# A change to a kernel

A Trainium2 kernel in raw Bass. Each change is traced through the code before it is run; then its result is given, and at the end why.

## The inputs

From the reference program:

~~~python
kernel_name = 'mk_seq_postln_d1_jaxref_r8_28d36d'
~~~

The reference program's inputs, by name, type and shape:

~~~text
L0_attn_x: float32 [2, 2048, 128]
L0_attn_Wq: float32 [8, 128, 128]
L0_attn_bq: float32 [8, 128]
L0_attn_Wk: float32 [8, 128, 128]
L0_attn_bk: float32 [8, 128]
L0_attn_Wv: float32 [8, 128, 128]
L0_attn_bv: float32 [8, 128]
L0_attn_Wo: float32 [8, 128, 128]
L0_attn_bo: float32 [8, 128]
L0_attn_ln1_s: float32 [8, 128]
L0_attn_ln1_b: float32 [8, 128]
L0_attn_Wf1: float32 [8, 128, 512]
L0_attn_bf1: float32 [8, 512]
L0_attn_Wf2: float32 [8, 512, 128]
L0_attn_bf2: float32 [8, 128]
L0_attn_ln2_s: float32 [8, 128]
L0_attn_ln2_b: float32 [8, 128]
L0_ffn_router_w: float32 [4, 128]
L0_ffn_rn_g: float32 [128]
L0_ffn_rn_b: float32 [128]
L0_ffn_w1: float32 [4, 128, 256]
L0_ffn_ln_g: float32 [4, 256]
L0_ffn_ln_b: float32 [4, 256]
L0_ffn_w2: float32 [4, 256, 128]
L0_ffn_on_g: float32 [128]
L0_ffn_on_b: float32 [128]
~~~

## The kernel

This version passes the check below. Parts that the changes do not touch are left out, as marked.

~~~python
import itertools
from contextlib import ExitStack
import concourse.bass as bass
from concourse import mybir
P = 128
CH = 512
TILES = CH // P
LAYERS = 8
UNITS = 4 * LAYERS
FB = 4
NPAR = 9 + FB
BQ, BK, BV, BO, S1, B1, S2, B2, BF2, BF1 = range(10)
WCOLS = (4 + 2 * FB) * P
QKV = 3 * P
WO = QKV
WF1 = WO + P
WF2 = WF1 + FB * P
CHUNKS = 8
EXPERTS = 4
H = 256
HB = 2 * EXPERTS
EW = EXPERTS * H
EPS_LN = 1e-6
EPS_OUT = 1e-5
EPS_GATE = 1e-8
TE = TILES * EXPERTS
EPS_Z = 1e-6
ALU = mybir.AluOpType
ACT = mybir.ActivationFunctionType
F32 = mybir.dt.float32
F32R = mybir.dt.float32r
AX = mybir.AxisListType
GELU = ACT.Gelu_apprx_tanh
def build(nc, x_in, w_in, par_in, const_in, w1_in, w2_in, moe_in, row_in, bias_in, out):
    with ExitStack() as ctx:
        def sb(name, shape, dt=F32):
            return ctx.enter_context(nc.sbuf_tensor(name, shape, dt))
        def sem(name):
            return ctx.enter_context(nc.semaphore(name))
# ... lines 40 to 45 left out
        Q = sb("Q", [P, 8 * CH])
# ... lines 47 to 51 left out
        V = sb("V", [P, 2 * CH])
# ... lines 53 to 78 left out
        def raw_part(at, n):
            return wraw[:, at:at + n]
# ... lines 81 to 91 left out
        LOW_ROWS = slice(32, 64)
        SROWS = 32 + EXPERTS
# ... lines 94 to 104 left out
        def small(n):
            at[0] += n
            return rz[:, at[0] - n:at[0]]
# ... lines 108 to 138 left out
        R = [ctx.enter_context(nc.psum_tensor(f"R{n}", [P, CH], F32)) for n in range(3)]
        O = [ctx.enter_context(nc.psum_tensor(f"O{h}", [P, CH], F32)) for h in "ab"]
        CB = [ctx.enter_context(nc.psum_tensor(f"C{h}", [P, CH], F32)) for h in "ab"]
        SV = ctx.enter_context(nc.psum_tensor("SV", [P, CH], F32))
        WO_BANK = (CB[1], O[1])
        K_BANK = (R[0], R[2])
        Q_BANK = (O[0], R[0])
        V_BANK = R[1]
        HIDDEN = (O[0], R[2], R[0], R[1], R[0], R[1], R[0], R[1])
        CENTRED = ((CB[0], CB[1]), (CB[0], R[2]))
        C, L = CB[1], (SV, CB[0])
# ... lines 150 to 245 left out
        def upto(u, h):
            return 2 * u + h + 1
        def hid_upto(u, m):
            return 2 * FB * u + m + 1
        def after(engine, semaphore, n):
            if n > 0:
                engine.wait_ge(semaphore, n)
        def half(h):
            return slice(h * CH, (h + 1) * CH)
        def ring(u, h):
            c = 2 * (u % 2) + h
            return slice(c * CH, (c + 1) * CH)
        def chunk(u, h):
            c = 2 * (u % 4) + h
            return slice(c * CH, (c + 1) * CH)
        def param(l, j, table=par):
            return table[:, l * NPAR + j:l * NPAR + j + 1]
        def raw(l, at, n):
            return wraw[:, l * WCOLS + at:l * WCOLS + at + n]
# ... lines 265 to 272 left out
        def centred(which, u, h):
            return R[1] if (which, u, h) == (1, UNITS - 1, 1) else CENTRED[which][h]
        def run(step):
            for s in range(UNITS + 1):
                step(s, projected(s), s < UNITS, 0 < s <= UNITS, 2 <= s < UNITS + 2, s >= 3)
        MIXED = (O[1], L[1])
        GATE_STEPS = 19
        MOMENT_STEPS = 6
        def run_moe(step):
            step(0, 1, True, True, True, False)
            step(0, 2, True, True, True, True)
            for it in range(2):
                step(it, 3, True, True, True, True)
                step(it, 4, True, True, True, True)
            step(2, 3, False, True, True, True)
            step(2, 4, False, False, True, True)
            step(2, 5, False, False, False, True)
        def upto_chunk(it, k):
            return it * 2 + (k + 1)
        def tile(t, at=0):
            return slice(at + t * P, at + (t + 1) * P)
        def par_tile(k, t):
            return tile(t, k % 2 * CH)
        def par_tiles(k):
            return slice(k % 2 * TILES, (k % 2 + 1) * TILES)
        def by_tile(ap):
            return ap.rearrange("p (t e) -> p t e", t=TILES)
        def over_experts(ap):
            return ap.unsqueeze(2).to_broadcast([P, TILES, EXPERTS])
        def over_tiles(ap, n):
            return ap.unsqueeze(1).to_broadcast([P, TILES, n])
        block = ctx.enter_context(nc.Block())
        @block.sync
        def _(sp):
# ... lines 307 to 334 left out
            sp.dma_start(x0[:, :], x_in).then_inc(x0_loaded, 16)
            def step(it, k, enters, routes, mixes, ends):
                if ends:
                    c = bass.ds((it * 2 + (k - 2)) * TILES, TILES)
# ... lines 339 to 344 left out
        def _(act):
# ... lines 346 to 374 left out
            def exp_z(u):
                act.wait_ge(lnz_done, u + 1)
                nc.scalar.activation(rz[:, :], rz[:, :], ACT.Exp, scale=-1.0).then_inc(rz_done, 1)
# ... lines 378 to 418 left out
            def rows_of_std(it, k):
                n = upto_chunk(it, k)
                act.wait_ge(std_turned, n)
                act.wait_ge(zeros_set, 2)
                after(act, expert_mm, (n - 1) * HB)
                nc.scalar.activation(std_rows, L[0][0:SROWS, :], ACT.Copy).then_inc(std_rows_done, 1)
            def normalised(it, k):
                n = upto_chunk(it, k)
                act.wait_ge(rstd_done[0], n)
                act.wait_ge(minus_mean_done[0], n)
                act.wait_ge(zt_mm, n)
                if n <= 2:
                    act.wait_ge(y_done[1], upto(UNITS - 2, 1))
                after(act, xb_done, n - 2)
                after(act, square_done, (n - 2) * TE)
                for t in range(TILES):
                    nc.scalar.activation(xt[:, par_tile(k, t)], C[:, tile(t)], ACT.Identity,
                                         bias=minus_mean[0][:, t:t + 1],
                                         scale=rstd[0][:, t:t + 1]).then_inc(xt_done, 1)
            def high_x(it, k):
                n = upto_chunk(it, k)
                act.wait_ge(xe_mm, n)
                after(act, expert_mm, (n - 2) * HB)
                if n <= 2:
                    act.wait_ge(wf1_mm, hid_upto(UNITS - 2, 2 * FB - 1))
                nc.scalar.activation(xe_h[:, half(k % 2)], C[:, :], ACT.Copy).then_inc(xe_h_done, 1)
# ... lines 445 to 460 left out
            def norm_sum(it, k):
                n = upto_chunk(it, k)
                act.wait_ge(rstd_done[2], n)
                act.wait_ge(minus_mean_done[2], n)
                after(act, out_stored, 16 * (n - 1))
                for t in range(TILES):
                    nc.scalar.activation(result[:, par_tile(k, t)], mix[:, par_tile(k, t)], ACT.Identity,
                                         bias=minus_mean[2][:, t:t + 1],
                                         scale=rstd[2][:, t:t + 1]).then_inc(result_done, 1)
            def roots_of_hidden(it, k):
                n = upto_chunk(it, k)
                act.wait_ge(square_done, n * TE)
                act.wait_ge(moe_eps_set, 1)
                nc.scalar.activation(hid_var[:, :], hid_var[:, :], ACT.Ln, bias=moe_eps[:, :]).then_inc(hid_ln_done, 1)
                act.wait_ge(hid_ln_done, n)
                after(act, std_split, 3 * (n - 1))
                nc.scalar.activation(hid_std[:, 0:TE], hid_var[:, :], ACT.Exp, scale=0.5).then_inc(hid_std_done, 1)
                after(act, gate_step, (n - 1) * GATE_STEPS)
                nc.scalar.activation(hid_std[:, TE:2 * TE], hid_var[:, :], ACT.Exp, scale=-0.5).then_inc(hid_std_done, 1)
            def exp_logits(it, k):
                n = upto_chunk(it, k)
                act.wait_ge(gate_step, (n - 1) * GATE_STEPS + 4)
                nc.scalar.activation(exps[:, :], logits[:, :], ACT.Exp).then_inc(exps_done, 1)
            def step(s, p, attends, feeds, ends, closes):
                nc.scalar.preload_act_table_set("natural_log_exp_and_others")
                if closes:
                    log_var(1, s - 3, 1)
                    root(1, s - 3, 1)
                if p is not None:
                    exp_k(p, 0)
                if feeds:
                    log_var(0, s - 1, 0)
                if p is not None:
                    exp_q(p, 0)
                if feeds:
                    root(0, s - 1, 0)
                if p is not None:
                    relu_q(p, 0)
                if feeds:
                    log_var(0, s - 1, 1)
                if s == UNITS - 1:
                    prepare()
                if p is not None:
                    exp_k(p, 1)
                if attends and s % 2 == 1:
                    log_z(s)
                if ends:
                    square(1, s - 2, 0)
                if feeds:
                    root(0, s - 1, 1)
                if p is not None:
                    exp_q(p, 1)
                    relu_q(p, 1)
                if ends:
                    log_var(1, s - 2, 0)
                if attends and s % 2 == 0:
                    log_z(s)
                if attends and s % 2 == 1:
                    exp_z(s)
                if ends:
                    root(1, s - 2, 0)
                if attends and s % 2 == 0:
                    exp_z(s)
                nc.scalar.preload_act_table_set("gelu_apprx_tanh_and_others")
                if feeds:
                    gelu_hidden(s - 1, 0)
                if ends:
                    gelu_feed(s - 2, 1)
                if feeds:
                    gelu_hidden(s - 1, 1)
                    gelu_hidden(s - 1, 2)
                    gelu_hidden(s - 1, 3)
                if attends:
                    gelu_attend(s, 0)
                    gelu_attend(s, 1)
                if feeds:
                    gelu_hidden(s - 1, 4)
                if s == UNITS:
                    normalised(0, 0)
                if feeds:
                    gelu_hidden(s - 1, 5)
                    gelu_hidden(s - 1, 6)
                if s == UNITS:
                    high_x(0, 0)
                if ends:
                    square(1, s - 2, 1)
                if attends:
                    square(0, s, 0)
                    high_square(0, s, 0)
                if feeds:
                    gelu_hidden(s - 1, 7)
                if attends:
                    square(0, s, 1)
                if feeds:
                    gelu_feed(s - 1, 0)
                if s == UNITS:
                    gelu_feed(s - 1, 1)
                    normalised(0, 1)
                    high_x(0, 1)
            for u in range(2):
                for h in range(2):
                    exp_k(u, h)
                    exp_q(u, h)
                    relu_q(u, h)
            run(step)
            def last_layer_norms():
                u = UNITS - 1
                nc.scalar.preload_act_table_set("natural_log_exp_and_others")
                log_var(1, u - 1, 1)
                root(1, u - 1, 1)
                square(1, u, 0)
                square(1, u, 1)
                log_var(1, u, 0)
                root(1, u, 0)
                log_var(1, u, 1)
                root(1, u, 1)
                roots_of_hidden(0, 0)
                exp_logits(0, 0)
                rows_of_std(0, 0)
            last_layer_norms()
            def step(it, k, enters, routes, mixes, ends):
                for m in range(HB):
                    if mixes:
                        relu(it, k - 1, m)
                    if ends and m == 4:
                        norm_mix(it, k - 2)
                    if enters and m == 6:
                        normalised(it, k + 1)
                if routes:
                    roots_of_hidden(it, k)
                    exp_logits(it, k)
                if enters:
                    high_x(it, k + 1)
                if routes:
                    rows_of_std(it, k)
                if ends:
                    norm_sum(it, k - 2)
            run_moe(step)
        @block.tensor
        def _(pe):
            pe.wait_ge(consts_set, 4)
            def product(bank, w_h, w_l, a_h, a_l):
                nc.tensor.matmul(bank, w_h, a_h, start=True, stop=False)
                nc.tensor.matmul(bank, w_h, a_l, start=False, stop=False)
                return nc.tensor.matmul(bank, w_l, a_h, start=False, stop=True)
            def fill(n, w):
                for _ in range(n):
                    nc.tensor.matmul(SV[:, 0:QKV], cen[:, :], w[:, 0:QKV], start=True, stop=True)
            def project(s, u, h, which):
                l = u // 4
                if u < 4:
                    pe.wait_ge(first_low, upto(u, h))
                else:
                    pe.wait_ge(xl_done[1], upto(u - 4, h))
                pe.wait_ge(wqkv_set, l + 1)
                if which == "K":
                    j, bank = 1, K_BANK[h]
                    if h == 0 and s >= 2:
                        pe.wait_ge(hid_done, hid_upto(s - 2, 6))
                    elif h == 0:
                        after(pe, reluq_done, upto(u - 1, 1))
                    elif s >= 3:
                        pe.wait_ge(norm_done[1], upto(s - 3, 1))
                    else:
                        after(pe, K_done, upto(u - 1, 1))
                elif which == "Q":
                    j, bank = 0, Q_BANK[h]
                    if h == 1:
                        pe.wait_ge(K_done, upto(u, 0))
                    elif s >= 2:
                        pe.wait_ge(gelu_done[1], upto(s - 2, 0))
                    else:
                        after(pe, reluq_done, upto(u - 1, 0))
                else:
                    j, bank = 2, V_BANK
                    if h == 0 and s >= 2:
                        pe.wait_ge(hid_done, hid_upto(s - 2, 7))
                    else:
                        after(pe, KV_done, upto(u, h) - 1)
                w = slice(j * P, (j + 1) * P)
                product(bank[:, :], wqkv_h[l % 2][:, w], wqkv_l[l % 2][:, w], xr_h[:, ring(u, h)],
                        xr_l[:, ring(u, h)]).then_inc(kvq_mm, 1)
            def attend_out(s, h, p):
                pe.wait_ge(V_done, upto(s, h))
                if s == 0:
                    pe.wait_ge(wfirst_loaded, 16)
                if h == 0:
                    after(pe, norm_done[0], upto(s - 1, 1))
                elif s > 1:
                    pe.wait_ge(gelu_done[1], upto(s - 2, 1))
                elif s == 1:
                    pe.wait_ge(gelu_done[0], upto(0, 1))
                nc.tensor.matmul(WO_BANK[h][:, :], raw(s // 4, WO, P), V[:, half(h)], start=True,
                                 stop=True).then_inc(wo_mm, 1)
            def hidden(u, m, p):
                l, h, j = u // 4, m // FB, m % FB
                s = u + 1
                pe.wait_ge(xl_done[0], upto(u, h))
                pe.wait_ge(wf_set, l + 1)
                if m >= 4:
                    pe.wait_ge(hid_done, hid_upto(u, m - 2))
                elif m == 0:
                    if p is not None:
                        pe.wait_ge(reluq_done, upto(p, 0))
                    elif s == UNITS - 1:
                        pe.wait_ge(gram_set, 2)
                    else:
                        pe.wait_ge(gelu_done[1], upto(s - 2, 0))
                elif m == 1:
                    if p is not None:
                        pe.wait_ge(K_done, upto(p, 1))
                    elif s == UNITS - 1:
                        pe.wait_ge(router_b_set, 1)
                    elif s >= 3:
                        pe.wait_ge(norm_done[1], upto(s - 3, 1))
                    else:
                        pe.wait_ge(hid_done, hid_upto(u - 1, 1))
                elif p is not None:
                    pe.wait_ge((reluq_done, KV_done)[m - 2], upto(p, 1))
                elif s == UNITS - 1:
                    pe.wait_ge(prep_copied, m - 1)
                else:
                    pe.wait_ge(hid_done, hid_upto(u - 1, m + 4))
                w = slice(j * P, (j + 1) * P)
                product(HIDDEN[m][:, :], wf1_h[l % 2][:, w], wf1_l[l % 2][:, w], x1_h[:, ring(u, h)],
                        x1_l[:, ring(u, h)]).then_inc(wf1_mm, 1)
            def feed_out(u, m):
                h, j = m // FB, m % FB
                if j == 0 and h == 1 and u + 1 < UNITS:
                    pe.wait_ge(gelu_done[0], upto(u + 1, 1))
                elif j == 0 and h == 1:
                    pe.wait_ge(gelu_done[1], upto(u - 1, 1))
                pe.wait_ge(hid_done, hid_upto(u, m))
                mm = nc.tensor.matmul(O[h][:, :], raw(u // 4, WF2 + j * P, P), hid[:, m * CH:(m + 1) * CH],
                                      start=(j == 0), stop=(j == FB - 1))
                if j == FB - 1:
                    mm.then_inc(wf2_mm, 1)
            def centre(which, u, h):
                pe.wait_ge(yl_done[which], upto(u, h))
                if h == 0:
# ... lines 701 to 748 left out
            def turn_std(it, k):
                n = upto_chunk(it, k)
                pe.wait_ge(std_split, 3 * n)
                if n == 1:
                    pe.wait_ge(ln_done[1], 2 * UNITS)
                else:
                    pe.wait_ge(std_rows_done, n - 1)
                for t in range(TILES):
                    mm = nc.tensor.transpose(L[0][0:SROWS, tile(t)], std_parts[:, SROWS * t:SROWS * (t + 1)], ident)
                mm.then_inc(std_turned, 1)
            def turn_z(it, k):
                n = upto_chunk(it, k)
                pe.wait_ge(z_done, n)
                if n == 1:
                    pe.wait_ge(norm_done[0], 2 * UNITS)
                else:
                    pe.wait_ge(xe_l_done, n - 1)
                for t in range(TILES):
                    mm = nc.tensor.transpose(C[:, tile(t)], z[:, par_tile(k, t)], ident)
                mm.then_inc(zt_mm, 1)
            def turn_x(it, k):
                n = upto_chunk(it, k)
                pe.wait_ge(xt_done, n * TILES)
                for t in range(TILES):
                    mm = nc.tensor.transpose(C[:, tile(t)], xt[:, par_tile(k, t)], ident)
                mm.then_inc(xe_mm, 1)
            def expert_hidden(it, k, m):
                n = upto_chunk(it, k)
                last = (n - 1) * HB
                if m >= 3:
                    pe.wait_ge(relu_done, last + m - 2)
                elif n > 1:
                    pe.wait_ge(relu_done, last + (-1, 0, -2)[m])
                elif m == 0:
                    pe.wait_ge(hid_done, hid_upto(UNITS - 1, 6))
                else:
                    pe.wait_ge(norm_done[1], upto(UNITS - 1, 1))
                w = tile(m)
                c = half(k % 2)
                nc.tensor.matmul(R[m % 3][:, :], w1_h[:, w], xe_h[:, c], start=True, stop=False)
                nc.tensor.matmul(R[m % 3][:, :], w1_h[:, w], xe_l[:, c], start=False, stop=False)
                nc.tensor.matmul(R[m % 3][:, :], w1_l[:, w], xe_h[:, c], start=False, stop=False)
                pe.wait_ge(std_rows_done, n)
                nc.tensor.matmul(R[m % 3][:, :], b_all[m // 4][:, tile(m % 4)], std_all, start=False,
                                 stop=True).then_inc(expert_mm, 1)
            def route(it, k):
                n = upto_chunk(it, k)
                pe.wait_ge(xe_l_done, n)
                pe.wait_ge(square_done, n * TE)
                for t in range(TILES):
                    o = O[0][:, t * EXPERTS:(t + 1) * EXPERTS]
                    nc.tensor.matmul(o, xe_h[:, par_tile(k, t)], rw_h[:, :], start=True, stop=False)
                    nc.tensor.matmul(o, xe_l[:, par_tile(k, t)], rw_h[:, :], start=False, stop=False)
                    mm = nc.tensor.matmul(o, xe_h[:, par_tile(k, t)], rw_l[:, :], start=False, stop=True)
                mm.then_inc(router_mm, 1)
            def gram(it, k, t):
                n = upto_chunk(it, k)
                pe.wait_ge(xe_l_done, n)
                if t == 0 and n == 1:
                    pe.wait_ge(gelu_done[1], upto(UNITS - 1, 0))
                elif t == 0:
                    after(pe, gate_step, (n - 2) * GATE_STEPS + 1)
                else:
                    pe.wait_ge(square_done, (n - 1) * TE + t * EXPERTS)
                nc.tensor.matmul(O[0][:, :], xe_h[:, par_tile(k, t)], gram_h, start=True, stop=False)
                nc.tensor.matmul(O[0][:, :], xe_l[:, par_tile(k, t)], gram_h, start=False, stop=False)
                nc.tensor.matmul(O[0][:, :], xe_h[:, par_tile(k, t)], gram_l, start=False,
                                 stop=True).then_inc(gram_mm, 1)
            def expert_out(it, k, t):
                n = upto_chunk(it, k)
                pe.wait_ge(relu_done, n * HB)
                if n == 1 and t < 2:
                    pe.wait_ge((gelu_done[1], norm_done[1])[t], upto(UNITS - 1, 1))
                after(pe, mix_done, ((n - 1) * TILES + t - 1) * EXPERTS)
                for m in range(HB):
                    mm = nc.tensor.matmul(MIXED[t % 2][:, tile(m // 2)], hid[:, tile(t, m * CH)], w2[:, tile(m)],
                                          start=(m % 2 == 0), stop=(m % 2 == 1))
                mm.then_inc(expert_out_mm, 1)
# ... lines 827 to 830 left out
                    project(s, p, 0, "K")
                    project(s, p, 0, "Q")
                if s == UNITS - 1:
                    prepare_turned(s)
                if feeds:
                    variance(0, s - 1, 0)
                if s == UNITS - 1:
                    prepare_router(s)
                if ends:
                    feed_out(s - 2, 5)
                if p is not None:
                    project(s, p, 0, "V")
                if feeds:
                    variance(0, s - 1, 1)
                if p is not None:
                    project(s, p, 1, "K")
                if ends:
                    feed_out(s - 2, 6)
                    centre(1, s - 2, 0)
                if s == 0:
                    fill(15, wqkv_h[0])
                if p is not None:
                    project(s, p, 1, "Q")
                    project(s, p, 1, "V")
                if s == UNITS - 1:
                    prepare_gram(s)
                if ends:
                    variance(1, s - 2, 0)
                    feed_out(s - 2, 7)
                if s == 1:
                    pe.wait_ge(ln_done[0], upto(0, 1))
                    pe.wait_ge(wf_set, 1)
                    fill(14, wf1_h[0])
                if feeds:
                    hidden(s - 1, 0, p)
                    hidden(s - 1, 1, p)
                if s == UNITS:
                    turn_z(0, 0)
                if feeds:
                    hidden(s - 1, 2, p)
                    hidden(s - 1, 3, p)
                if s == 0:
                    fill(14, wqkv_h[0])
                if attends:
                    attend_out(s, 0, p)
                if feeds:
                    feed_out(s - 1, 0)
                if attends:
                    attend_out(s, 1, p)
                if feeds:
                    hidden(s - 1, 4, p)
                    feed_out(s - 1, 1)
                    hidden(s - 1, 5, p)
                    hidden(s - 1, 6, p)
                if s == UNITS:
                    turn_x(0, 0)
                if ends:
                    centre(1, s - 2, 1)
                if feeds:
                    hidden(s - 1, 7, p)
                if attends:
                    centre(0, s, 0)
                if feeds:
                    feed_out(s - 1, 2)
                if attends:
                    centre(0, s, 1)
                if feeds:
                    feed_out(s - 1, 3)
                if s == UNITS:
                    turn_z(0, 1)
                if ends:
                    variance(1, s - 2, 1)
                if s == UNITS:
                    feed_out(s - 1, 4)
                    feed_out(s - 1, 5)
                    feed_out(s - 1, 6)
                    feed_out(s - 1, 7)
                    turn_x(0, 1)
            for u in range(2):
                for h in range(2):
                    for which in "KQV":
                        project(-1, u, h, which)
            run(step)
            def last_layer_norms():
                u = UNITS - 1
                gram(0, 0, 0)
                centre(1, u, 0)
                gram(0, 0, 1)
                variance(1, u, 0)
                centre(1, u, 1)
                gram(0, 0, 2)
                variance(1, u, 1)
                gram(0, 0, 3)
                route(0, 0)
                turn_std(0, 0)
            pe.wait_ge(w1_set, 2)
            pe.wait_ge(rw_set, 2)
            pe.wait_ge(b_set, 4)
            pe.wait_ge(gram_set, 2)
            pe.wait_ge(zeros_set, 2)
            last_layer_norms()
            def step(it, k, enters, routes, mixes, ends):
                for m in range(HB):
                    if mixes:
                        expert_hidden(it, k - 1, m)
                    if routes and m % 2 == 0:
                        gram(it, k, m // 2)
                    if enters and m == 1:
                        turn_z(it, k + 1)
                if routes:
                    route(it, k)
                if enters:
                    turn_x(it, k + 1)
                if mixes:
                    expert_out(it, k - 1, 0)
                if routes:
                    turn_std(it, k)
                if mixes:
                    expert_out(it, k - 1, 1)
                    expert_out(it, k - 1, 2)
                    expert_out(it, k - 1, 3)
            run_moe(step)
        @block.vector
        def _(dve):
            nc.vector.memset(epsz[:, :], EPS_Z).then_inc(eps_set, 1)
            nc.vector.memset(eps_ln[:, :], EPS_LN).then_inc(eps_set, 1)
            nc.vector.memset(mean_all[:, :], 1.0 / P).then_inc(consts_set, 1)
            nc.vector.memset(mean_r[:, :].bitcast(F32), 1.0 / P).then_inc(consts_set, 1)
            def split_qkv_first():
                dve.wait_ge(wqkv_loaded, 16)
                nc.vector.tensor_copy(wqkv_h[0][:, :], raw(0, 0, QKV)).then_inc(wqkv_high, 1)
                dve.wait_ge(wqkv_high, 1)
                nc.vector.tensor_tensor(wqkv_l[0][:, :], raw(0, 0, QKV), wqkv_h[0][:, :].bitcast(F32),
                                        ALU.subtract).then_inc(wqkv_set, 1)
            def split_f_first():
                dve.wait_ge(wfirst_loaded, 16)
                nc.vector.tensor_copy(wf1_h[0][:, :], raw(0, WF1, FB * P)).then_inc(wf_high, 1)
                dve.wait_ge(wf_high, 1)
                nc.vector.tensor_tensor(wf1_l[0][:, :], raw(0, WF1, FB * P), wf1_h[0][:, :].bitcast(F32),
                                        ALU.subtract).then_inc(wf_set, 1)
            def split_first(c):
                u, h = c // 2, c % 2
                dve.wait_ge(x_loaded[c], 16)
                after(dve, kvq_mm, 3 * upto(u - 2, h))
                nc.vector.tensor_copy(xr_h[:, ring(u, h)], x[:, chunk(u, h)]).then_inc(first_high, 1)
            def min_k(u, h):
                n = upto(u, h)
                dve.wait_ge(expk_done, n)
                nc.vector.tensor_scalar(expk[:, half(h)], expk[:, half(h)], 1.0, None,
                                        ALU.min).then_inc(mink_done, 1)
            def make_k(u, h):
                c = 2 * (u % 4) + h
                dve.wait_ge(mink_done, upto(u, h))
                nc.vector.scalar_tensor_tensor(out=Kt[:, half(h)], in0=K_BANK[h][:, :], scalar=param(u // 4, BK, bias1),
                                               in1=expk[:, half(h)], op0=ALU.add, op1=ALU.max,
                                               accum_out=ksp[:, c:c + 1]).then_inc(K_done, 1)
            def k_by_v(u, h):
                n = upto(u, h)
                c = 2 * (u % 4) + h
                dve.wait_ge(kvq_mm, 3 * n)
                dve.wait_ge(K_done, n)
                nc.vector.scalar_tensor_tensor(out=Kt[:, half(h)], in0=V_BANK[:, :], scalar=param(u // 4, BV),
                                               in1=Kt[:, half(h)], op0=ALU.add, op1=ALU.mult,
                                               accum_out=kvp[:, c:c + 1]).then_inc(KV_done, 1)
            def sums(u):
                b = u % 4 // 2
                dve.wait_ge(KV_done, upto(u, 1))
                nc.vector.tensor_reduce(ks[:, b:b + 1], ksp[:, 4 * b:4 * b + 4], AX.X, ALU.add).then_inc(sums_done, 1)
                nc.vector.tensor_reduce(kv[:, b:b + 1], kvp[:, 4 * b:4 * b + 4], AX.X, ALU.add).then_inc(sums_done, 1)
            def min_q(u, h):
                dve.wait_ge(expq_done, upto(u, h))
                nc.vector.tensor_scalar(expq[:, half(h)], expq[:, half(h)], 1.0, 1.0, ALU.min,
                                        ALU.subtract).then_inc(minq_done, 1)
            def make_q(u, h):
                n = upto(u, h)
                dve.wait_ge(minq_done, n)
                dve.wait_ge(reluq_done, n)
                nc.vector.scalar_tensor_tensor(out=Q[:, chunk(u, h)], in0=expq[:, half(h)], scalar=1.0,
                                               in1=reluq[:, half(h)], op0=ALU.add,
                                               op1=ALU.add).then_inc(Q_done, 1)
            def attend(u, h):
                b = u % 4 // 2
                dve.wait_ge(rz_done, u + 1)
                dve.wait_ge(sums_done, 2 * (u // 2 + 1))
                after(dve, wo_mm, upto(u - 1, h))
                nc.vector.scalar_tensor_tensor(out=V[:, half(h)], in0=Q[:, chunk(u, h)], scalar=kv[:, b:b + 1],
                                               in1=rz[:, half(h)], op0=ALU.mult,
                                               op1=ALU.mult).then_inc(V_done, 1)
            def sum_y(which, u, h):
                g = y[which][:, half(h)]
                dve.wait_ge(gelu_done[which], upto(u, h))
                if which == 0 and u < 4:
                    nc.vector.tensor_tensor(g, g, x[:, chunk(u, h)], ALU.add).then_inc(y_done[0], 1)
                else:
                    t = (x[:, chunk(u, h)], x1[:, ring(u, h)])[which]
                    b = param(u // 4 - 1, B2) if which == 0 else param(u // 4, B1)
                    nc.vector.scalar_tensor_tensor(out=g, in0=t, scalar=b, in1=g, op0=ALU.add,
                                                   op1=ALU.add).then_inc(y_done[which], 1)
            def high_y(which, u, h):
                dve.wait_ge(y_done[which], upto(u, h))
                after(dve, *newer(which, u, h, centre_mm))
                nc.vector.tensor_copy(y_h[:, half(h)], y[which][:, half(h)]).then_inc(yh_done[which], 1)
            def low_y(which, u, h):
                dve.wait_ge(yh_done[which], upto(u, h))
                nc.vector.tensor_tensor(y_l[:, half(h)], y[which][:, half(h)], y_h[:, half(h)].bitcast(F32),
                                        ALU.subtract).then_inc(yl_done[which], 1)
            def high_square(which, u, h):
                assert which == h == 1
                dve.wait_ge(sq_done[1], upto(u, 1))
                after(dve, var_mm[1], upto(u - 1, 1))
                nc.vector.tensor_copy(sq_h[:, half(1)], y[1][:, half(1)]).then_inc(sqh_done[1], 1)
            def low_square(which, u, h):
                dve.wait_ge(sq_done[which], upto(u, h))
                dve.wait_ge(sqh_done[which], u + 1)
                nc.vector.tensor_tensor(sq_l[:, half(which)], y[which][:, half(h)], sq_h[:, half(which)].bitcast(F32),
                                        ALU.subtract).then_inc(sql_done[which], 1)
            def entered(which, u, h):
                return (x1[:, ring(u, h)], x[:, chunk(u, h)])[which]
            def normalise(which, u, h):
                t = entered(which, u, h)
                dve.wait_ge(rs_done[which], upto(u, h))
                nc.vector.scalar_tensor_tensor(out=t, in0=centred(which, u, h)[:, :], scalar=param(u // 4, (S1, S2)[which]),
                                               in1=rs[:, half(h)], op0=ALU.mult,
                                               op1=ALU.mult).then_inc(norm_done[which], 1)
            def high(which, u, h):
                t = entered(which, u, h)
                b = param(u // 4, (B1, B2)[which])
                dve.wait_ge(norm_done[which], upto(u, h))
                if which == 1 and u // 4 == LAYERS - 1:
                    nc.vector.tensor_scalar(t, t, b, None, ALU.add).then_inc(xf_done, 1)
                elif which == 1:
# ... lines 1062 to 1066 left out
            def low(which, u, h):
                if which == 1 and u // 4 == LAYERS - 1:
                    return
                high, low = ((x1_h, x1_l), (xr_h, xr_l))[which]
# ... lines 1071 to 1091 left out
            Z, MIX, SUM = range(3)
# ... lines 1093 to 1127 left out
            def stats_z(it, k):
                dve.wait_ge(zt_mm, upto_chunk(it, k))
                yield from statistics(Z, it, k, C)
            def scale_x(it, k):
                n = upto_chunk(it, k)
                dve.wait_ge(rstd_done[Z], n)
                dve.wait_ge(moments_step[Z], n * MOMENT_STEPS)
                nc.vector.scalar_tensor_tensor(out=minus_mean[Z], in0=mean[Z], scalar=-1.0,
                                               in1=rstd[Z], op0=ALU.mult,
                                               op1=ALU.mult).then_inc(minus_mean_done[Z], 1)
                nc.vector.tensor_tensor(x_var[:, par_tiles(k)], var[Z], rstd[Z][:, :], ALU.mult).then_inc(x_var_done, 1)
                yield
                dve.wait_ge(x_var_done, 3 * n - 2)
                nc.vector.tensor_tensor(x_var[:, par_tiles(k)], x_var[:, par_tiles(k)], rstd[Z][:, :], ALU.mult).then_inc(x_var_done, 1)
                yield
                dve.wait_ge(x_var_done, 3 * n - 1)
                nc.vector.tensor_scalar(x_var[:, par_tiles(k)], x_var[:, par_tiles(k)], EPS_OUT, None, ALU.add).then_inc(x_var_done, 1)
            def low_x(it, k):
                n = upto_chunk(it, k)
                c = half(k % 2)
                dve.wait_ge(xe_h_done, n)
                nc.vector.tensor_tensor(xe_l[:, c], C[:, :], xe_h[:, c].bitcast(F32), ALU.subtract).then_inc(xe_l_done, 1)
            def squares(it, k, t):
                n = upto_chunk(it, k)
                dve.wait_ge(gram_mm, (n - 1) * TILES + t + 1)
                if t == 0:
                    after(dve, hid_std_done, 2 * (n - 1))
                for e in range(EXPERTS):
                    i = t * EXPERTS + e
                    nc.vector.scalar_tensor_tensor(out=unused[:, tile(i % 8)], in0=O[0][:, tile(e)], scalar=1.0,
                                                   in1=xt[:, par_tile(k, t)], op0=ALU.mult, op1=ALU.mult,
                                                   accum_out=hid_var[:, i:i + 1]).then_inc(square_done, 1)
                    yield
            def split_std(it, k):
                n = upto_chunk(it, k)
                parts = std_parts.rearrange("p (t j e) -> p t j e", t=TILES, j=SROWS // EXPERTS)
                std = by_tile(hid_std[:, 0:TE])
                high = by_tile(std_h[:, :].bitcast(F32))
                dve.wait_ge(hid_std_done, 2 * n - 1)
                nc.vector.tensor_copy(std_h[:, :], hid_std[:, 0:TE]).then_inc(std_split, 1)
                dve.wait_ge(std_split, 3 * n - 2)
                if n == 1:
                    dve.wait_ge(zeros_set, 1)
                nc.vector.tensor_copy(parts[:, :, 0::8, :],
                                      high.unsqueeze(2).to_broadcast([P, TILES, 2, EXPERTS])).then_inc(std_split, 1)
                nc.vector.tensor_tensor(parts[:, :, 1, :], std, high, ALU.subtract).then_inc(std_split, 1)
            def gates(it, k):
# ... lines 1175 to 1177 left out
                def previous():
                    dve.wait_ge(gate_step, first + done[0])
# ... lines 1180 to 1249 left out
                assert done[0] == GATE_STEPS
            def mix_tile(it, k, t):
                n = upto_chunk(it, k)
                first = ((n - 1) * TILES + t) * EXPERTS
                dve.wait_ge(expert_out_mm, (n - 1) * TILES + t + 1)
                dve.wait_ge(gate_step, n * GATE_STEPS)
                for e in range(EXPERTS):
                    c = k % 2 * TE + t * EXPERTS + e
                    o = mix[:, par_tile(k, t)]
                    if e == 0:
                        nc.vector.tensor_scalar(o, MIXED[t % 2][:, tile(e)], gate[:, c:c + 1], None,
                                                ALU.mult).then_inc(mix_done, 1)
                    else:
                        dve.wait_ge(mix_done, first + e)
                        nc.vector.scalar_tensor_tensor(out=o, in0=MIXED[t % 2][:, tile(e)], scalar=gate[:, c:c + 1],
                                                       in1=o, op0=ALU.mult, op1=ALU.add).then_inc(mix_done, 1)
                    yield
# ... lines 1267 to 1269 left out
            def stats_sum(it, k):
                dve.wait_ge(sum_done, upto_chunk(it, k))
                yield from statistics(SUM, it, k, mix[:, half(k % 2)])
            def negate_mean(which, it, k):
                dve.wait_ge(rstd_done[which], upto_chunk(it, k))
                dve.wait_ge(moments_step[which], upto_chunk(it, k) * MOMENT_STEPS)
                nc.vector.scalar_tensor_tensor(out=minus_mean[which], in0=mean[which], scalar=-1.0, in1=rstd[which],
                                               op0=ALU.mult, op1=ALU.mult).then_inc(minus_mean_done[which], 1)
            def weave(*sequences):
                ended = object()
                left = list(sequences)
                while left:
                    left = [sequence for sequence in left if next(sequence, ended) is not ended]
            def step(s, p, attends, feeds, ends, closes):
# ... lines 1284 to 1301 left out
                if p is not None:
                    make_k(p, 1)
                    k_by_v(p, 1)
                if p is not None and p % 2 == 1:
                    sums(p)
                if feeds:
# ... lines 1308 to 1314 left out
                if feeds:
                    normalise(0, s - 1, 1)
                if attends and s % 2 == 1:
                    attend(s, 0)
                if feeds:
                    high(0, s - 1, 1)
                if attends and s % 2 == 0:
                    attend(s, 0)
                    attend(s, 1)
                if attends and s % 2 == 1:
                    attend(s, 1)
                if p is not None:
                    make_q(p, 0)
                if feeds:
                    low(0, s - 1, 1)
                if s == UNITS:
                    weave(stats_z(0, 0))
                    add_input(0, 1)
                if ends:
                    sum_y(1, s - 2, 1)
                    high_y(1, s - 2, 1)
                    normalise(1, s - 2, 0)
                    low_y(1, s - 2, 1)
                if s == UNITS:
                    weave(scale_x(0, 0))
                if attends:
                    sum_y(0, s, 0)
                    sum_y(0, s, 1)
                    high_y(0, s, 0)
                    low_y(0, s, 0)
                    high_y(0, s, 1)
                if p is not None:
                    min_q(p, 1)
                if ends:
                    high_square(1, s - 2, 1)
                if attends:
                    low_y(0, s, 1)
                if ends:
                    low_square(1, s - 2, 1)
                if attends:
                    low_square(0, s, 0)
                if ends:
                    high(1, s - 2, 0)
                if s == UNITS:
                    low_x(0, 0)
                    weave(stats_z(0, 1))
                if ends:
                    low(1, s - 2, 0)
                if feeds:
                    sum_y(1, s - 1, 0)
                    high_y(1, s - 1, 0)
                if p is not None:
                    make_q(p, 1)
                if feeds:
                    low_y(1, s - 1, 0)
                if s == UNITS:
                    weave(scale_x(0, 1))
                    sum_y(1, s - 1, 1)
                    high_y(1, s - 1, 1)
                    low_y(1, s - 1, 1)
                    low_x(0, 1)
            split_qkv_first()
            split_first(0)
            split_first(1)
            dve.wait_ge(par_loaded, 16)
            nc.vector.tensor_scalar(bias1[:, :], par[:, :], 1.0, None, ALU.add).then_inc(consts_set, 1)
            split_first(2)
            split_first(3)
            dve.wait_ge(consts_loaded, 32)
            nc.vector.tensor_copy(cen[:, :], consts[:, P:2 * P]).then_inc(consts_set, 1)
            dve.wait_ge(consts_set, 4)
            for u in range(2):
                for h in range(2):
                    min_k(u, h)
                    make_k(u, h)
                    k_by_v(u, h)
                    if u % 2 == 1 and h == 1:
                        sums(u)
                    min_q(u, h)
                    make_q(u, h)
                    split_first(2 * u + h + 4)
            split_f_first()
            run(step)
            def last_layer_norms():
                u = UNITS - 1
                weave(squares(0, 0, 0))
                normalise(1, u - 1, 1)
                high(1, u - 1, 1)
                weave(squares(0, 0, 1))
                high_square(1, u, 1)
                low_square(1, u, 1)
                weave(squares(0, 0, 2))
                normalise(1, u, 0)
                high(1, u, 0)
                weave(squares(0, 0, 3))
                normalise(1, u, 1)
                high(1, u, 1)
                gating = gates(0, 0)
                weave(itertools.islice(gating, 7))
                split_std(0, 0)
                weave(gating)
            last_layer_norms()
            def step(it, k, enters, routes, mixes, ends):
                none = iter(())
                gating = gates(it, k) if routes else none
                if enters:
                    add_input(it, k + 1)
                weave(squares(it, k, 0) if routes else none, stats_mix(it, k - 2) if ends else none)
                weave(squares(it, k, 1) if routes else none, stats_z(it, k + 1) if enters else none)
                if ends:
                    negate_mean(MIX, it, k - 2)
                weave(squares(it, k, 2) if routes else none, scale_x(it, k + 1) if enters else none)
                if routes:
                    weave(squares(it, k, 3))
                weave(itertools.islice(gating, 7))
                if routes:
                    split_std(it, k)
                if enters:
                    low_x(it, k + 1)
                weave(mix_tile(it, k - 1, 0) if mixes else none, itertools.islice(gating, 4))
                summing = stats_sum(it, k - 2) if ends else none
                weave(mix_tile(it, k - 1, 1) if mixes else none, itertools.islice(gating, 3), summing)
                weave(mix_tile(it, k - 1, 2) if mixes else none, gating)
                weave(mix_tile(it, k - 1, 3) if mixes else none)
                if ends:
                    negate_mean(SUM, it, k - 2)
            run_moe(step)
        @block.gpsimd
        def _(pool):
            nc.gpsimd.memset(moe_eps[:, :], EPS_OUT).then_inc(moe_eps_set, 1)
            nc.gpsimd.memset(mhalf[:, :], -0.5).then_inc(mhalf_set, 1)
            pool.wait_ge(mhalf_set, 1)
            def low_first(c):
                u, h = c // 2, c % 2
                pool.wait_ge(first_high, c + 1)
                nc.gpsimd.tensor_tensor(xr_l[:, ring(u, h)], x[:, chunk(u, h)], xr_h[:, ring(u, h)].bitcast(F32),
                                        ALU.subtract).then_inc(first_low, 1)
            def split_weights(l, part):
                if part == 0:
                    pool.wait_ge(wrest_loaded[l - 1], 16)
                    if l >= 2:
                        pool.wait_ge(kvq_mm, 3 * upto(4 * (l - 2) + 3, 1))
                    nc.gpsimd.tensor_copy(wqkv_h[l % 2][:, :], raw(l, 0, QKV)).then_inc(wqkv_high, 1)
                elif part == 1:
                    pool.wait_ge(wqkv_high, l + 1)
                    nc.gpsimd.tensor_tensor(wqkv_l[l % 2][:, :], raw(l, 0, QKV), wqkv_h[l % 2][:, :].bitcast(F32),
                                            ALU.subtract).then_inc(wqkv_set, 1)
                elif part == 2:
                    if l >= 2:
                        pool.wait_ge(wf1_mm, hid_upto(4 * (l - 2) + 3, 2 * FB - 1))
                    else:
                        pool.wait_ge(wf_high, 1)
                    nc.gpsimd.tensor_copy(wf1_h[l % 2][:, :], raw(l, WF1, FB * P)).then_inc(wf_high, 1)
                else:
                    pool.wait_ge(wf_high, l + 1)
                    nc.gpsimd.tensor_tensor(wf1_l[l % 2][:, :], raw(l, WF1, FB * P), wf1_h[l % 2][:, :].bitcast(F32),
                                            ALU.subtract).then_inc(wf_set, 1)
            def two_experts(w, n):
                return w[:, half(n)].rearrange("p (e h) -> p e h", e=2)
            def centre_w1(n):
                pool.wait_ge(prep, 3)
                nc.gpsimd.tensor_tensor(two_experts(w1c, n), two_experts(w1, n),
                                        w1_mean[:, 2 * n:2 * n + 2].unsqueeze(2).to_broadcast([P, 2, H]),
                                        ALU.subtract).then_inc(w1c_set, 1)
            def set_zeros_and_rn_b():
                pool.wait_ge(moe_loaded, 16 * 5)
                pool.wait_ge(on_loaded, 16)
                nc.gpsimd.memset(std_parts, 0.0).then_inc(zeros_set, 1)
                nc.gpsimd.tensor_copy(rn_b_all, moe_small[:, 1:2].to_broadcast([P, P])).then_inc(rn_b_set, 1)
            def split_rw():
                nc.gpsimd.tensor_copy(rw_h[:, :], rw).then_inc(rw_set, 1)
                pool.wait_ge(rw_set, 1)
                nc.gpsimd.tensor_tensor(rw_l[:, :], rw, rw_h[:, :].bitcast(F32), ALU.subtract).then_inc(rw_set, 1)
            def scale_w1(n):
                pool.wait_ge(w1c_set, 1 + n)
                nc.gpsimd.tensor_tensor(w1[:, half(n)], w1c[:, half(n)], g_all[:, half(n)],
                                        ALU.mult).then_inc(w1c_set, 1)
            def high_bias():
                pool.wait_ge(wf1_mm, hid_upto(4 * 6 + 3, 2 * FB - 1))
                for n in range(2):
                    nc.gpsimd.tensor_copy(b_all[n][:, :], b_raw[:, half(n)]).then_inc(b_set, 1)
            def low_bias(n):
                pool.wait_ge(b_set, 2 + n)
                nc.gpsimd.tensor_tensor(b_all[n][LOW_ROWS, :], b_raw[LOW_ROWS, half(n)],
                                        b_all[n][LOW_ROWS, :].bitcast(F32), ALU.subtract).then_inc(b_set, 1)
            def high_w1():
                pool.wait_ge(b_set, 4)
                pool.wait_ge(kvq_mm, 3 * upto(UNITS - 2, 1))
                pool.wait_ge(w1c_set, 4)
                nc.gpsimd.tensor_copy(w1_h, w1).then_inc(w1_set, 1)
            def low_w1():
                pool.wait_ge(w1_set, 1)
                nc.gpsimd.tensor_tensor(w1_l, w1, w1_h.bitcast(F32), ALU.subtract).then_inc(w1_set, 1)
                pool.wait_ge(kvq_mm, 3 * (2 * UNITS))
                nc.gpsimd.memset(std_all.bitcast(F32), 0.0).then_inc(zeros_set, 1)
            def step(s, p, attends, feeds, ends, closes):
                if 3 <= s < UNITS - 1:
                    pool.wait_ge(xl_done[1], upto(s - 3, 1))
                if s < UNITS - 4:
                    split_weights(s // 4 + 1, s % 4)
                if s == UNITS - 3:
                    high_bias()
                if s == UNITS - 2:
                    low_bias(1)
                if UNITS - 11 <= s < UNITS:
                    pool.wait_ge(xh_done[0], upto(s - 1, 0))
                if s in (UNITS - 11, UNITS - 10):
                    centre_w1(s - (UNITS - 11))
                if s == UNITS - 9:
                    set_zeros_and_rn_b()
                if s == UNITS - 8:
                    split_rw()
                if s in (UNITS - 7, UNITS - 6):
                    scale_w1(s - (UNITS - 7))
                if s == UNITS - 3:
                    low_bias(0)
                if s == UNITS - 2:
                    high_w1()
                if s == UNITS - 1:
                    low_w1()
            def to_minus_half(which, it, k):
                pool.wait_ge(var_eps_done[which], upto_chunk(it, k))
                nc.gpsimd.tensor_tensor(rstd[which][:, :], var_eps[which][:, :], mhalf[:, 0:TILES],
                                        ALU.pow).then_inc(rstd_done[which], 1)
            def x_to_minus_half(it, k):
                pool.wait_ge(x_var_done, 3 * upto_chunk(it, k))
                nc.gpsimd.tensor_tensor(x_rstd[:, par_tiles(k)], x_var[:, par_tiles(k)], mhalf[:, 0:TILES], ALU.pow).then_inc(x_rstd_done, 1)
# ... lines 1542 to 1559 left out
            x_to_minus_half(0, 0)
            def step(it, k, enters, routes, mixes, ends):
                if ends:
                    to_minus_half(1, it, k - 2)
                if mixes:
                    add_on_b(it, k - 1)
                if enters:
                    to_minus_half(0, it, k + 1)
                    x_to_minus_half(it, k + 1)
# ... lines 1569 to 1574 left out
def kernel(**inputs):
# ... lines 1576 to 1587 left out
    before = np.tril(np.ones((EXPERTS, EXPERTS)), -1)
# ... lines 1589 to 1603 left out
    args = [nc.dram_tensor(k + "_dram", v.shape, F32, kind="ExternalInput").ap() for k, v in arrays.items()]
    out = nc.dram_tensor("out_dram", (x.shape[1], P), F32, kind="ExternalOutput").ap()
# ... lines 1606 to 1609 left out
~~~

## The check

Each version is built for the chip and then run in the instruction-level simulator with its race detector on. The run must end, and the outputs must be finite and agree with the reference within bounds. A version can fail by a data race, a semaphore race, a deadlock, NaN or inf, wrong values, a read of memory that it has not written, or a refusal by the build. The simulator fills memory that was never written with NaN and refuses most reads of bytes that still belong to an earlier tile.

## Change 1, to the kernel above

~~~diff
--- before.py
+++ after.py
@@ -933,20 +933,21 @@
                 for m in range(HB):
                     if mixes:
                         expert_hidden(it, k - 1, m)
-                    if routes and m % 2 == 0:
-                        gram(it, k, m // 2)
+                    if routes and m in (0, 2, 4, 7):
+                        gram(it, k, (0, 2, 4, 7).index(m))
                     if enters and m == 1:
                         turn_z(it, k + 1)
-                if routes:
-                    route(it, k)
                 if enters:
                     turn_x(it, k + 1)
                 if mixes:
                     expert_out(it, k - 1, 0)
                 if routes:
+                    route(it, k)
+                if mixes:
+                    expert_out(it, k - 1, 1)
+                if routes:
                     turn_std(it, k)
                 if mixes:
-                    expert_out(it, k - 1, 1)
                     expert_out(it, k - 1, 2)
                     expert_out(it, k - 1, 3)
             run_moe(step)
@@ -1426,14 +1427,13 @@
                 weave(squares(it, k, 2) if routes else none, scale_x(it, k + 1) if enters else none)
                 if routes:
                     weave(squares(it, k, 3))
-                weave(itertools.islice(gating, 7))
+                if enters:
+                    low_x(it, k + 1)
                 if routes:
                     split_std(it, k)
-                if enters:
-                    low_x(it, k + 1)
-                weave(mix_tile(it, k - 1, 0) if mixes else none, itertools.islice(gating, 4))
+                weave(mix_tile(it, k - 1, 0) if mixes else none)
                 summing = stats_sum(it, k - 2) if ends else none
-                weave(mix_tile(it, k - 1, 1) if mixes else none, itertools.islice(gating, 3), summing)
+                weave(mix_tile(it, k - 1, 1) if mixes else none, itertools.islice(gating, 7), summing)
                 weave(mix_tile(it, k - 1, 2) if mixes else none, gating)
                 weave(mix_tile(it, k - 1, 3) if mixes else none)
                 if ends:
~~~

### Trace

1. The diff, in order.
 - PE `step` (MoE): `gram` for t=3 moves from m=6 to m=7. Bank O[0]; `gram_mm`.
 - PE `step`: `route` moves from before `turn_x` to after `expert_out(…, 0)`, and `expert_out(…, 1)` now precedes `turn_std`. Banks O[0], MIXED = (O[1], CB[0]), L[0] = SV; `router_mm`, `expert_out_mm`, `std_turned`.
 - DVE `step`: the standalone `weave(itertools.islice(gating, 7))` goes; `low_x(it, k + 1)` comes before `split_std`; `mix_tile` 0 runs without gating; the first seven gating pulls join `mix_tile` 1, and the rest join `mix_tile` 2. Semaphores `gate_step`, `xe_h_done`, `xe_l_done`, `std_split`, `mix_done`.
 - The ACT and Pool programs are untouched.

2. The gram index. `(0, 2, 4, 7).index(m)` gives t = 0, 1, 2, 3 at m = 0, 2, 4, 7, so every t is issued once and in order. For t=3 `gram` waits `square_done >= (n-1)*TE + 12`, with TE=16. DVE's `squares(…, 2)` supplies this before `squares(…, 3)`. The four `gram_mm` increments per chunk remain; this hunk closes.

3. Does the moved `route` overwrite O[0] while it is being read? It waits `square_done >= n*TE`, so all sixteen squares reading O[0] are complete. `expert_out` 0 and 1 write O[1] and CB[0], which are different banks. The next chunk's `gram` t=0 waits `gate_step >= (n-2)*19+1`. The reading gate line is left out, but the wait itself is unchanged.

4. Does PE circle on `expert_out(…, 0)` ahead of `route`? It needs `relu_done >= n*HB` for chunk k-1. ACT issues all eight `relu` calls at the start of its step, before `roots_of_hidden`. At (0,1), the previous chunk is n=1 and its `expert_hidden` calls come earlier on PE. `expert_out` 1 for n=1 waits `norm_done[1]`, produced in DVE's `last_layer_norms`. Neither wait needs this step's `route`. No cycle on PE alone.

5. DVE at the first MoE trip, `step(0, 1, True, True, True, False)`: n=2 for the routed chunk and n=3 for the entering one. `gating = gates(0, 1)` only creates a generator (`weave` advances it with `next`), so no gate instruction is issued yet. After `squares` 3 comes `low_x(0, 2)`:
 `dve.wait_ge(xe_h_done, n)` with n=3.
 `xe_h_done` is incremented in `high_x` only. Calls (0,0) and (0,1) in the last attention step bring it to 2. The third must be `high_x(0, 2)`.

6. Where is `high_x(0, 2)` on ACT? The unchanged MoE step reads: relu/`normalised` loop, then
 `roots_of_hidden(it, k)`, `exp_logits(it, k)`, and only then `high_x(it, k + 1)`.
 `exp_logits(0, 1)` has `act.wait_ge(gate_step, (n - 1) * GATE_STEPS + 4)`, which is 19+4 = 23. ScalarE's queue is strict FIFO by the Trainium skill's TensorE page, and this wait stands in ACT's own stream, so `high_x(0, 2)` cannot pass it.

7. Can `gate_step` reach 23 before `low_x(0, 2)` finishes? Chunk 0's gates in `last_layer_norms` bring it to 19 (`assert done[0] == GATE_STEPS`). The next gate instructions belong to `gates(0, 1)`, whose first pull is now `weave(mix_tile(it, k - 1, 1)…, itertools.islice(gating, 7), summing)`. In DVE's order that lies after `low_x`, `split_std` and `mix_tile` 0. Formerly the seven pulls preceded `low_x`, and that is where 23 came from. The body of `gates` is partly left out, but it runs only when DVE's program pulls it, and no printed line elsewhere increments `gate_step`.

8. So DVE waits at `xe_h_done >= 3` (value 2), ACT waits at `gate_step >= 23` (value 19), and each holds the other's increment behind its own wait. `roots_of_hidden(0, 1)` itself passes: `square_done` reaches 32, `std_split` is 3, `gate_step` is 19.

9. The rest, briefly. PE's `turn_x(0, 2)` can go on, since `normalised` lies before ACT's wait. `route(0, 1)` completes too, yet nobody on DVE reaches the gates that use it. `split_std` before gating needs `hid_std_done >= 3`, which ACT supplies, so that swap alone would close. `mix_tile` uses `gate[:, c]` at `k % 2 * TE`, a half distinct from the one chunk k addresses.

10. Forecast: the ACT–DVE cycle occurs on every schedule in the first MoE step, with no earlier fault found in the printed lines. The run is expected to stop with both engines waiting.

Verdict before the run: it deadlocks (chance of passing: 3 in 100).

### Result

The version deadlocked.

~~~text
DeadlockException: Deadlock detected!
simulate(): machine quiescent with 15 timeline(s) still parked — deadlock:
  Core 0: DVE waits for ACT, ACT waits for DVE.
  Core 0: DVE is stuck at I-12377 (TensorTensor, kernel.py:1150): xe_h_done (Sem210) is 2 and must be >= 3. ACT I-3051 (Activation, kernel.py:444) would add 1, but comes 2 instructions after I-3048, where ACT is stuck; 5 more instr
~~~

## Trying a fix

Steps 5 to 8 found it: the message's `xe_h_done` 2 against 3 is DVE's `low_x(0, 2)`, and ACT's stop before `high_x` is `exp_logits(0, 1)`. ACT must issue `high_x` before `exp_logits`; this keeps the later gating.

~~~diff
--- before.py
+++ after.py
@@ -589,8 +589,8 @@
                 if routes:
                     roots_of_hidden(it, k)
-                    exp_logits(it, k)
                 if enters:
                     high_x(it, k + 1)
                 if routes:
+                    exp_logits(it, k)
                     rows_of_std(it, k)
                 if ends:
~~~

`high_x(0, 2)` needs `xe_mm >= 3` and `expert_mm >= 8`; PE reaches both before `route(0, 1)`, without a gate. DVE then passes `low_x`, `split_std` and `mix_tile` 0, and its gates release `exp_logits`. The buffers keep their guards: `xe_h` by `expert_mm`, `std_parts` by `hid_std_done` after `rows_of_std`. The remaining risk is a left-out wait in `gates`, the sum or Pool that relied on the old order; it seems small. Chance of passing: 88 in 100.

The patched version passed the check.

The run confirms that issuing `high_x` before `exp_logits` cures the deadlock and that no left-out wait relied on the old order; the patched version was not run on a chip. "without a gate" needs a limit: `gram(0, 1, 0)` waits `gate_step >= 1`, which chunk 0 supplies. The patch gives up issuing `exp_logits` ahead of `high_x`. Pulling enough of `gating` before `low_x` to bring `gate_step` to 23 should also serve, but takes back part of the change; it was not run, and how many pulls that takes depends on the left-out body of `gates`.

## Why change 1 failed

The deciding rule comes from the code's program order and waits: an increment that stands behind an unmet wait in its own engine's stream cannot arrive. Before the change, `weave(itertools.islice(gating, 7))` ahead of `low_x` protected these lines. A chip would hang too: the waits are ordinary semaphore waits, and the Trainium skill's TensorE page calls ACT and DVE strict FIFO (not run on a chip).

The trace in hindsight. The forecast was right, and steps 5 to 8 decided it. The first result confirms the DVE half exactly, and that ACT is stuck before the increment; the semaphore ACT waits on is not printed, but the pass with only `high_x` and `exp_logits` exchanged bears out the reading. Step 7 rests partly on the left-out body of `gates`, though its generator order and the `assert` are printed; step 3's gate read of O[0] and step 9's remark on the halves of `gate` also rest on it. The patched version keeps the moved `route` and the `gram` indices, so its pass is consistent with those closures.

To carry over. When a consumer on one engine is moved ahead of other work on that engine, check what its producer's engine waits for before producing: if an earlier wait there needs the work just moved behind, the two engines lock.
